# A change to a kernel

A Trainium2 kernel in raw Bass. Each change is traced through the code before it is run; then its result is given, and at the end why.

## The inputs

The reference program's inputs, by name, type and shape:

~~~text
x: float32 [2, 2048, 512]
condB_tauraws: float32 [2]
cond_256: float32 [2, 128]
condB_bn2: float32 [2]
cond_1024: float32 [2, 512]
itok_B_0_30: int32 [2]
itok_B_0_8: int32 [2]
itok_B_0_7: int32 [2]
L0_cond_tau_ctx: float32 []
L0_cond_Wg: float32 [512, 1024]
L0_cond_bg: float32 [512]
L0_cond_Wn1: float32 [128, 512]
L0_cond_bn1: float32 [128]
L0_cond_Wsoma: float32 [512, 512]
L0_cond_bsoma: float32 [512]
L0_cond_Wtemp: float32 [512, 512]
L0_cond_btemp: float32 [512]
L0_cond_Wout: float32 [512, 512]
L0_cond_gamma: float32 [512]
L0_cond_beta: float32 [512]
L1_cond_W: float32 [32, 512, 512]
L1_cond_b: float32 [32, 512]
L2_cond_W1: float32 [10, 512, 128]
L2_cond_b1: float32 [10, 128]
L2_cond_W2: float32 [10, 128, 512]
L2_cond_b2: float32 [10, 512]
L2_cond_gamma: float32 [10, 512]
L2_cond_beta: float32 [10, 512]
L3_cond_weight: float32 [8, 512, 512]
L3_cond_bias: float32 [8, 512]
~~~

## The kernel

This version passes the check below. Parts that the changes do not touch are left out, as marked.

~~~python
from contextlib import ExitStack
import concourse.bass as bass
from concourse import mybir
P = 128
BLK = 512
ALU = mybir.AluOpType
ACT = mybir.ActivationFunctionType
F32 = mybir.dt.float32
F32R = mybir.dt.float32r
I32 = mybir.dt.int32
EPS = 1e-5
def after(engine, semaphore, count):
    if not isinstance(count, int) or count > 0:
        engine.wait_ge(semaphore, count)
def residual_chain_kernel(nc: bass.Bass, t: dict, out: bass.AP):
    B, SEQ, E = t["x"].shape
    NC = E // P
    NBLK = B * SEQ // BLK
    PER_SEQ = SEQ // BLK
    TILES = BLK // P
    D = t["condB_tauraws"].shape[0]
# ... lines 22 to 24 left out
    x_tiles = t["x"].rearrange("b (n p) e -> (b n) p e", p=P)
    out_tiles = out.rearrange("b (n p) e -> (b n) p e", p=P)
    x1_tiles = nc.dram_tensor("x1_scratch", (NBLK * TILES, P, E), F32, kind="Internal").ap()
    with ExitStack() as ctx:
        def sb(name, shape, dt=F32):
            return ctx.enter_context(nc.sbuf_tensor(name, shape, dt))
        def sem(name):
            return ctx.enter_context(nc.semaphore(name))
# ... lines 33 to 37 left out
        wn2_h, wn2_l = sb("wn2_h", [P, D, P], F32R), sb("wn2_l", [P, D, P], F32R)
        x_tok = sb("x_tok", [P, 2, E])
# ... lines 40 to 44 left out
        h_h, h_l = sb("h_h", [P, BLK], F32R), sb("h_l", [P, BLK], F32R)
        mod = sb("mod", [P, D, BLK])
        soma = sb("soma", [P, NC, BLK])
# ... lines 48 to 54 left out
        gamma_row = sb("gamma_row", [P, E])
        ident = sb("ident", [P, P])
        names = ["bg", "bsoma", "btemp", "beta0"]
        cols = {n: sb("col_" + n, [P, NC]) for n in names}
        col_bn1 = sb("col_bn1", [P, 1])
        col_bn2 = sb("col_bn2", [P, D])
        col_wn2 = sb("col_wn2", [P, D])
        blend = sb("blend", [P, D, NC])
        dblend = sb("dblend", [P, D, NC])
        w_blend = sb("w_blend", [P, D, NC])
        taus = sb("taus", [P, 1 + D])
# ... lines 66 to 76 left out
        idx = sb("idx", [1, 8], I32)
        pt = [ctx.enter_context(nc.psum_tensor(f"pt{i}", [P, 512], F32)) for i in range(2)]
# ... lines 79 to 87 stand in the diff
        setup_done = sem("setup_done")
        consts_v = sem("consts_v")
        consts_a = sem("consts_a")
        w_turned = sem("w_turned")
        w_hi = sem("w_hi")
        w_lo = sem("w_lo")
        tx_done, h1_mm, soma_mm, mod_mm, z_mm, wt_mm, wo_mm = (
            sem(n) for n in ("tx_done", "h1_mm", "soma_mm", "mod_mm", "z_mm", "wt_mm", "wo_mm"))
        xcopy, ctx_hi, h1_gelu, h1_hi, soma_g, mod_t, z_t, weighed, temp_hi, gate_t, s_hi = (
            sem(n) for n in ("xcopy", "ctx_hi", "h1_gelu", "h1_hi", "soma_g", "mod_t", "z_t",
                             "weighed", "temp_hi", "gate_t", "s_hi"))
        xlo, ctx_scan, ctx_carry, ctx_lo, h1_lo, s_prod, s_lo, gated, prods, traces, tr_carry = (
            sem(n) for n in ("xlo", "ctx_scan", "ctx_carry", "ctx_lo", "h1_lo", "s_prod", "s_lo",
                             "gated", "prods", "traces", "tr_carry"))
        blended, temp_lo, ln_stats, ln_mv, ln_centred, x1_ready = (
            sem(n) for n in ("blended", "temp_lo", "ln_stats", "ln_mv", "ln_centred", "x1_ready"))
        pool_step, ln_rstd = sem("pool_step"), sem("ln_rstd")
        y_in = [sem(f"y_in{s}") for s in range(2)]
        out_done = [sem(f"out_done{s}") for s in range(2)]
        (ty_done, l1_mm, tn_done, w1_mm, xx_mm, l3_mm) = (
            sem(n) for n in ("ty_done", "l1_mm", "tn_done", "w1_mm", "xx_mm", "l3_mm"))
        (y_hi, x2_hi, x2_all, relu_done, hid_hi, n2_act, n2_dve, x3_hi) = (
            sem(n) for n in ("y_hi", "x2_hi", "x2_all", "relu_done", "hid_hi", "n2_act", "n2_dve", "x3_hi"))
        (y_lo, x2_lo, hid_lo, ln2_stats, ln2_mv, x3_sum, x3_lo, out_ready) = (
            sem(n) for n in ("y_lo", "x2_lo", "hid_lo", "ln2_stats", "ln2_mv", "x3_sum", "x3_lo",
                             "out_ready"))
        ln2_rstd = sem("ln2_rstd")
        setup_v, stats_seen = sem("setup_v"), sem("stats_seen")
        l1_hi, l1_lo, l2_hi, l2_lo, l3_hi, l3_lo = (
            sem(n) for n in ("l1_hi", "l1_lo", "l2_hi", "l2_lo", "l3_hi", "l3_lo"))
        l1_eye, l3_eye, l3_turned, bias_mm, bias_done = (
            sem(n) for n in ("l1_eye", "l3_eye", "l3_turned", "bias_mm", "bias_done"))
# ... lines 120 to 135 left out
        def tile_of(tiles, i, j):
            return tiles[bass.ds(i * TILES + j, 1)].rearrange("a p e -> (a p) e")
# ... lines 138 to 145 left out
        ]
# ... lines 147 to 158 stand in the diff
                _, src, raw = L0W[n]
                if n == 3:
                    sp.wait_ge(w_turned, W_BEFORE[2])
                if n in (4, 5):
# ... lines 163 to 168 stand in the diff
                    src = tile_of(x1_tiles, 0, j)
                else:
                    src = tile_of(x_tiles, i, j)
                sp.dma_start(x_tok[:, j % 2, :], src).then_inc(x_in[j % 2], 16)
            def load_again(j, k):
                after(sp, x1_out[k % 2], (j * 2 + k // 2) * 16)
                sp.dma_start(x_again[:, k % 2, :], tile_of(x_tiles, j, k)).then_inc(again_in[k % 2], 16)
# ... lines 176 to 187 stand in the diff
                j = i - 1
                load_x(i + 1, 0)
                load_x(i + 1, 1)
                load_again(j, 0)
                load_again(j, 1)
                if weights:
                    weights()
                load_x(i + 1, 2)
                load_x(i + 1, 3)
                store_x1(j, 0)
                store_x1(j, 1)
                load_again(j, 2)
                load_again(j, 3)
                store_x1(j, 2)
                store_x1(j, 3)
# ... lines 203 to 208 left out
            sp.wait_ge(w_turned, W_BEFORE[5] + W_COUNT[5])
# ... lines 210 to 212 left out
            sp.wait_ge(idx_in, 48)
# ... lines 214 to 223 left out
            with nc.allow_non_contiguous_dma(reason="bias columns, a few hundred words"):
                for b in range(B):
                    sp.dma_start(seq["b1"][:, b, :], cols_of(t["L1_cond_b"], cat(b))).then_inc(lw_in[b], 16)
                    sp.dma_start(seq["lb1"][:, b, 0:1], cols_of(t["L2_cond_b1"], lang(b))).then_inc(lw_in[b], 16)
                    for n, src in (("b2", "L2_cond_b2"), ("gamma2", "L2_cond_gamma"), ("beta2", "L2_cond_beta")):
                        sp.dma_start(seq[n][:, b, :], cols_of(t[src], lang(b))).then_inc(lw_in[b], 16)
            def load_l1(b, half):
                src = t["L1_cond_W"][bass.ds(cat(b), 1)].rearrange("a (k p) o -> p (a k) o", p=P)
                sp.dma_start(l1_raw[b][half], src[:, 2 * half:2 * half + 2, :]).then_inc(l1_in[b], 16)
# ... lines 233 to 282 left out
            for done, count in ((l1_hi, NC), (l1_lo, NC), (bias_mm, 1)):
                sp.wait_ge(done, count)
            load_b3(0)
            load_b3(1)
            def second_l3():
                for done, count in ((l1_hi, 2 * NC), (l1_lo, 2 * NC), (bias_mm, 2)):
                    sp.wait_ge(done, count)
# ... lines 290 to 293 left out
            def step2(i, prev, nxt):
                if nxt:
                    load_y(i + 1, 0)
                    load_y(i + 1, 1)
                    load_y(i + 1, 2)
                if prev:
                    store_out(i - 1, 0)
                if nxt:
                    load_y(i + 1, 3)
                if prev:
                    store_out(i - 1, 1)
                    store_out(i - 1, 2)
                    store_out(i - 1, 3)
            second_l3()
            step2(1, True, True)
            second_l2()
            with sp.Fori(2, NBLK - 1) as i:
                step2(i, True, True)
            step2(NBLK - 1, True, False)
            step2(NBLK, True, False)
            for s in range(2):
# ... lines 315 to 338 stand in the diff
            pool.wait_ge(pool_step, 5)
# ... lines 340 to 355 left out
            def x_lo_part(i, k):
                tok = slice(k * P, (k + 1) * P)
                pool.wait_ge(xcopy, i * TILES + (k + 1))
                if k == 0:
                    pool.wait_ge(z_mm, i * NC)
                nc.gpsimd.tensor_tensor(x_l[:, :, tok], x_t[:, :, tok], x_h[:, :, tok].bitcast(F32),
                                        ALU.subtract).then_inc(xlo, 1)
# ... lines 363 to 395 left out
            def adapter_lo(b):
                pool.wait_ge(l2_hi, b * 2 + 1)
                wh, wl = w1_w(b)
                nc.gpsimd.tensor_tensor(wl, l2_raw[b][:, 0, :].rearrange("p (k a) -> p k a", k=NC),
                                        wh.bitcast(F32), ALU.subtract).then_inc(l2_lo, 1)
                pool.wait_ge(l2_hi, b * 2 + 2)
                wh, wl = w2_w(b)
                nc.gpsimd.tensor_tensor(wl, l2_raw[b][:, 1, :], wh.bitcast(F32), ALU.subtract).then_inc(l2_lo, 1)
# ... lines 404 to 435 left out
        def _(pe):
            def product(acc, pairs, start=True, stop=True):
                n = len(pairs)
                for q, (ah, al, bh, bl) in enumerate(pairs):
                    nc.tensor.matmul(acc, ah, bh, start=start and q == 0, stop=False)
                    nc.tensor.matmul(acc, ah, bl, start=False, stop=False)
                    last = nc.tensor.matmul(acc, al, bh, start=False, stop=stop and q == n - 1)
                return last
            def turn(acc, sources, stop=True):
                for q, src in enumerate(sources):
                    last = nc.tensor.matmul(acc[:, q * P:(q + 1) * P], src, ident[:, :], is_transpose=True,
                                            start=(q == 0), stop=stop and (q == 3), skip_group_check=True)
# ... lines 448 to 457 stand in the diff
                        pe.wait_ge(w_lo, c - 3)
                    pieces = ([raw[:, 0, out_cols(q)] for q in range(4)] if n == 0 else
                              [raw[:, q, out_cols(k)] for q in range(4)])
                    turn(pm[c % 4], pieces).then_inc(w_turned, 1)
            def ready(n):
# ... lines 463 to 480 stand in the diff
                    else:
                        after(pe, z_t, i * NC + (m - 1))
# ... lines 483 to 511 stand in the diff
                    o = out_cols(m)
                    nc.tensor.matmul(pm[m][:, :], wt_h[:, c, o], t_h[:, c, :], start=(c == 0), stop=False)
                    nc.tensor.matmul(pm[m][:, :], wt_h[:, c, o], t_l[:, c, :], start=False, stop=False)
                    last = nc.tensor.matmul(pm[m][:, :], wt_l[:, c, o], t_h[:, c, :], start=False,
# ... lines 516 to 529 stand in the diff
                        part(c, m)
            def out_product(j, k):
                if k == 0:
                    pe.wait_ge(gate_t, j * NC + NC)
                    pe.wait_ge(s_hi, j * NC + NC)
                    pe.wait_ge(s_lo, j * NC + NC)
                tok = out_cols(k)
                product(pm[k][:, :], [(s_h[:, c, tok], s_l[:, c, tok], wo_h[:, c, :], wo_l[:, c, :])
                                      for c in range(NC)]).then_inc(wo_mm, 1)
            def step(i):
                temp_product(i - 1)
                h1_product(i)
                soma_product(i)
                mod_product(i)
                z_product(i)
                for k in range(TILES):
# ... lines 546 to 571 stand in the diff
                pe.wait_ge(l1_eye, (b + 1) * NC)
# ... lines 573 to 577 left out
                for m in range(NC):
                    for c in range(NC):
                        last = nc.tensor.matmul(pc[1][:, 2 * m:2 * m + 1], l1_chunk(b, c)[:, out_cols(m)],
                                                cols["beta0"][:, c:c + 1], start=(c == 0), stop=(c == NC - 1))
                last.then_inc(bias_mm, 1)
            def turn_l3(b, k, bank):
# ... lines 584 to 587 left out
                turn(bank, [l3_raw[:, q, out_cols(k)] for q in range(4)]).then_inc(l3_turned, 1)
            def turn_y(i, k, shared=False):
# ... lines 590 to 595 left out
                turn(pt[k % 2], [x_tok[:, k % 2, out_cols(c)] for c in range(NC)]).then_inc(ty_done, 1)
            def l1_product(i, b, m):
# ... lines 598 to 607 left out
                o = out_cols(m)
                wh, wl = l1_w(b)
# ... lines 610 to 615 stand in the diff
                product(pc[0][:, :], [(wh[:, c, :], wl[:, c, :], c_h[:, c, :], c_l[:, c, :])
                                      for c in range(NC)]).then_inc(w1_mm, 1)
            def xx_product(i, b, k):
# ... lines 619 to 623 left out
                tok = out_cols(k)
# ... lines 625 to 630 left out
            def turn_n2(j, chunks):
                for c in chunks:
# ... lines 633 to 638 left out
                    turn(pt[c % 2], [stage_a[:, k, out_cols(c)] for k in range(TILES)]).then_inc(tn_done, 1)
# ... lines 640 to 653 left out
            def step2(i, b, bp, nxt, weights=False):
# ... lines 655 to 684 left out
            temp_product(NBLK - 1)
            pe.wait_ge(l1_hi, NC)
            pe.wait_ge(l1_lo, NC)
# ... lines 688 to 690 left out
            for k in range(TILES):
                out_product(NBLK - 1, k)
            l1_product(0, 0, 2)
# ... lines 694 to 701 stand in the diff
            pe.wait_ge(l3_hi, NC)
# ... lines 703 to 710 left out
            step2(1, 0, 0, True, weights=True)
            pe.wait_ge(l3_hi, 2 * NC)
# ... lines 713 to 720 stand in the diff
            step2(NBLK - 1, 1, 1, False)
            l3_product(NBLK - 2, 1, 3)
            turn_n2(NBLK - 1, range(NC))
            for k in range(TILES):
# ... lines 725 to 732 stand in the diff
                    nc.scalar.activation(hi, pm[c % 4][:, :], ACT.Identity, scale=W_SCALE[n]).then_inc(w_hi, 1)
            def copy_x(i, k):
                tok = slice(k * P, (k + 1) * P)
                act.wait_ge(tx_done, i * TILES + (k + 1))
# ... lines 737 to 739 left out
                src = pt[k % 2][:, :].rearrange("p (c q) -> p c q", c=NC)
                nc.scalar.activation(x_h[:, :, tok], src, ACT.Identity)
                nc.scalar.activation(x_t[:, :, tok], src, ACT.Identity).then_inc(xcopy, 1)
            def context_hi(i, c):
                if c == 0:
                    after(act, z_mm, i * NC)
                act.wait_ge(ctx_scan, i * NC + (c + 1))
                nc.scalar.activation(c_h[:, c, :], ctx_t[:, c % 2, :], ACT.Identity).then_inc(ctx_hi, 1)
            def hidden(i):
                act.wait_ge(h1_mm, i + 1)
                after(act, h1_lo, i)
                nc.scalar.activation(h1[:, :], pt[0][:, :], ACT.Gelu, bias=col_bn1[:, 0:1]).then_inc(h1_gelu, 1)
                act.wait_ge(h1_gelu, i + 1)
                after(act, mod_mm, i * D)
                nc.scalar.activation(h_h[:, :], h1[:, :], ACT.Identity).then_inc(h1_hi, 1)
            def gate_tanh(j, m):
                act.wait_ge(wt_mm, j * NC + (m + 1))
                after(act, s_lo, j * NC + (m - 1))
                nc.scalar.activation(gate[:, m % 2, :], pm[m][:, :], ACT.Tanh, bias=cols["btemp"][:, m:m + 1],
                                     scale=0.5).then_inc(gate_t, 1)
# ... lines 760 to 772 left out
            def soma_gelu(i, m):
                act.wait_ge(soma_mm, i * NC + (m + 1))
                after(act, s_prod, i * NC + (m - 3))
                nc.scalar.activation(soma[:, m, :], pc[m % 2][:, :], ACT.Gelu,
                                     bias=cols["bsoma"][:, m:m + 1]).then_inc(soma_g, 1)
            def mod_tanh(i):
# ... lines 779 to 785 stand in the diff
                after(act, temp_lo, i * NC + (m - 1))
                nc.scalar.activation(tr1[:, m % 2, :], pc[m % 2][:, :], ACT.Tanh, bias=cols["bg"][:, m:m + 1],
                                     scale=0.5).then_inc(z_t, 1)
            def weigh(i, m):
                act.wait_ge(traces, (i * NC + (m + 1)) * D)
                act.wait_ge(tr_carry, (i * NC + (m + 1)) * D)
                nc.scalar.activation(tr0[:, m % 2, :], tr0[:, m % 2, :], ACT.Identity,
                                     scale=w_blend[:, 0, m:m + 1]).then_inc(weighed, 1)
            def temporal_hi(i, m):
# ... lines 795 to 804 stand in the diff
                copy_x(i + 1, 0)
                weigh(i, 3)
                copy_x(i + 1, 1)
# ... lines 808 to 814 stand in the diff
                context_hi(i, 0)
                soma_gelu(i, 1)
                context_hi(i, 1)
                context_hi(i, 2)
# ... lines 819 to 847 stand in the diff
                act.wait_ge(l1_eye, (b + 1) * NC)
                for k in range(NC):
                    nc.scalar.activation(l1_w(b)[0][:, k, :], l1_chunk(b, k), ACT.Identity).then_inc(l1_hi, 1)
            def adapter_hi(b):
                act.wait_ge(l2_in[b], 32)
                nc.scalar.activation(w1_w(b)[0], l2_raw[b][:, 0, :].rearrange("p (k a) -> p k a", k=NC),
                                     ACT.Identity).then_inc(l2_hi, 1)
                nc.scalar.activation(w2_w(b)[0], l2_raw[b][:, 1, :], ACT.Identity).then_inc(l2_hi, 1)
# ... lines 856 to 867 left out
            def x2_parts(i, b, m):
# ... lines 869 to 873 left out
                nc.scalar.activation(x_t[:, m, :], pc[m % 2][:, :], ACT.Identity,
                                     bias=seq["b1b2"][:, b, m:m + 1]).then_inc(x2_hi, 1)
            def x2_beta(i, b, m):
                after(act, x3_sum, i * NC + (m - 3))
                act.wait_ge(x2_hi, i * NC + (m + 1))
                nc.scalar.activation(soma[:, m, :], x_t[:, m, :], ACT.Identity,
                                     bias=seq["beta_b2"][:, b, m:m + 1]).then_inc(x2_all, 1)
# ... lines 881 to 884 left out
            def relu_part(i, b):
                act.wait_ge(w1_mm, i + 1)
                after(act, hid_lo, i)
                nc.scalar.activation(h1[:, :], pc[0][:, :], ACT.Relu, bias=seq["lb1"][:, b, 0:1]).then_inc(relu_done, 1)
                act.wait_ge(relu_done, i + 1)
                after(act, xx_mm, i * TILES)
                nc.scalar.activation(h_h[:, :], h1[:, :], ACT.Identity).then_inc(hid_hi, 1)
            def normalise(i, k):
                act.wait_ge(ln2_rstd, i + 1)
# ... lines 894 to 900 stand in the diff
                x2_parts(i, b, 1)
                x3_hi_part(i - 1, 2)
                x3_hi_part(i - 1, 3)
# ... lines 904 to 909 stand in the diff
                x2_beta(i, b, 1)
                relu_part(i, b)
                if nxt:
                    copy_y(i + 1, 2)
                x2_beta(i, b, 2)
                if nxt:
                    copy_y(i + 1, 3)
                x2_beta(i, b, 3)
                if weights:
                    subject_hi(1, 0, pt[1])
                    subject_hi(1, 1, pc[1])
                normalise(i, 0)
                normalise(i, 1)
                if weights:
                    subject_hi(1, 2, pt[1])
                    subject_hi(1, 3, pc[1])
# ... lines 926 to 941 left out
            act.wait_ge(l2_lo, 2)
# ... lines 943 to 948 left out
            step2(1, 0, True, weights=True)
# ... lines 950 to 957 stand in the diff
                x3_hi_part(NBLK - 1, m)
        @block.vector
# ... lines 960 to 967 stand in the diff
                    nc.vector.scalar_tensor_tensor(lo, pm[c % 4][:, :], W_SCALE[n], f32(hi), ALU.mult,
                                                   ALU.subtract).then_inc(w_lo, 1)
            def x_lo_part(i, k):
                tok = slice(k * P, (k + 1) * P)
                dve.wait_ge(xcopy, i * TILES + k + 1)
                after(dve, z_mm, i * NC)
                nc.vector.tensor_tensor(x_l[:, :, tok], x_t[:, :, tok], f32(x_h[:, :, tok]),
                                        ALU.subtract).then_inc(xlo, 1)
# ... lines 976 to 985 left out
            def split_context(i, c):
# ... lines 987 to 993 stand in the diff
                scan_context(i, 1)
                carry_context(i, 0)
                split_context(i, 0)
# ... lines 997 to 1002 stand in the diff
                carry_context(i, 3)
                split_context(i, 3)
            def hidden_lo(i):
                dve.wait_ge(h1_hi, i + 1)
                after(dve, mod_mm, i * D)
                nc.vector.tensor_tensor(h_l[:, :], h1[:, :], f32(h_h[:, :]), ALU.subtract).then_inc(h1_lo, 1)
            def gate_soma(j, m):
                dve.wait_ge(gate_t, j * NC + (m + 1))
                dve.wait_ge(soma_g, j * NC + (m + 1))
# ... lines 1012 to 1031 left out
            def modulate(i, m):
                dve.wait_ge(gated, i * NC + (m + 1))
                dve.wait_ge(mod_t, i * D + D)
# ... lines 1035 to 1038 left out
            def scan_traces(i, m):
                after(dve, tr_carry, (i * NC + (m - 3)) * D)
                for d, tr in enumerate((tr0, tr1)):
                    dve.wait_ge(prods, i * (D * NC) + (m * D + d + 1))
# ... lines 1043 to 1045 left out
                for d, tr in enumerate((tr0, tr1)):
                    dve.wait_ge(traces, i * (D * NC) + (m * D + d + 1))
# ... lines 1048 to 1053 left out
            def temporal_lo(i, m):
                after(dve, wt_mm, i * NC)
# ... lines 1056 to 1076 stand in the diff
                scan_traces(i, 3)
            def norm_stats(j, k):
                dve.wait_ge(wo_mm, j * TILES + (k + 1))
                after(dve, ln_mv, j * TILES + (k - 3))
                nc.vector.bn_stats(stats[:, k, :], pm[k][:, :]).then_inc(ln_stats, 1)
                dve.wait_ge(ln_stats, j * TILES + (k + 1))
# ... lines 1083 to 1086 left out
                nc.vector.scalar_tensor_tensor(normed[:, k % 2, :], pm[k][:, :], mv[:, k, 0:1], gamma_row[:, :],
# ... lines 1088 to 1094 left out
            def tail(i):
# ... lines 1096 to 1101 left out
                norm_stats(j, 2)
                norm_sum(j, 1)
# ... lines 1104 to 1113 stand in the diff
            nc.vector.memset(carry[:, :, :], 0.0).then_inc(setup_v, 1)
# ... lines 1115 to 1130 stand in the diff
                                    ALU.add).then_inc(setup_v, 1)
            dve.wait_ge(setup_v, 7 + B + D)
            dve.wait_ge(setup_done, 1)
            for d in range(D):
                nc.vector.tensor_scalar(wn2_h[:, d, :], ident[:, :], 0.0, col_wn2[:, d:d + 1], ALU.mult,
                                        ALU.add).then_inc(setup_v, 1)
            dve.wait_ge(setup_v, 7 + B + 2 * D)
# ... lines 1138 to 1154 stand in the diff
                dve.wait_ge(bias_mm, b + 1)
                dve.wait_ge(lw_in[b], 16 * 5)
                share = pc[1][:, 0:2 * NC].rearrange("p (c q) -> p c q", q=2)[:, :, 0]
                nc.vector.tensor_tensor(seq["b1"][:, b, :], share, seq["b1"][:, b, :], ALU.add).then_inc(setup_v, 1)
                dve.wait_ge(setup_v, 7 + B + 2 * D + b + 1)
# ... lines 1160 to 1177 left out
            def x3_sum_part(j, b, m):
# ... lines 1179 to 1183 left out
                nc.vector.scalar_tensor_tensor(gate[:, m % 2, :], pt[m % 2][:, :], seq["gamma2"][:, b, m:m + 1],
                                               soma[:, m, :], ALU.mult, ALU.add).then_inc(x3_sum, 1)
# ... lines 1186 to 1190 left out
            def hid_lo_part(i):
                dve.wait_ge(hid_hi, i + 1)
                nc.vector.tensor_tensor(h_l[:, :], h1[:, :], f32(h_h[:, :]), ALU.subtract).then_inc(hid_lo, 1)
            def output(j, b, k):
# ... lines 1195 to 1197 left out
                nc.vector.tensor_tensor(ctx_t[:, k % 2, :], bank[:, :], mod[:, b, :], ALU.add).then_inc(out_ready, 1)
# ... lines 1199 to 1209 left out
            def step2(i, b, bp, nxt, weights=False):
# ... lines 1211 to 1313 left out
~~~

## The check

Each version is built for the chip and then run in the instruction-level simulator with its race detector on. The run must end, and the outputs must be finite and agree with the reference within bounds. A version can fail by a data race, a semaphore race, a deadlock, NaN or inf, wrong values, a read of memory that it has not written, or a refusal by the build. The simulator fills memory that was never written with NaN and refuses most reads of bytes that still belong to an earlier tile.

## Change 1, to the kernel above

~~~diff
--- before.py
+++ after.py
@@ -79,9 +79,10 @@
         pc = [ctx.enter_context(nc.psum_tensor(f"pc{i}", [P, 512], F32)) for i in range(2)]
         pm = [ctx.enter_context(nc.psum_tensor(f"pm{i}", [P, 512], F32)) for i in range(4)]
         x_in = [sem(f"x_in{s}") for s in range(2)]
+        first_in = [sem(f"first_in{s}") for s in range(2)]
         again_in = [sem(f"again_in{s}") for s in range(2)]
         x1_out = [sem(f"x1_out{s}") for s in range(2)]
-        small_in = sem("small_in")
+        small_in, wide_in = sem("small_in"), sem("wide_in")
         weight_in = [sem(f"weight_in{n}") for n in range(6)]
         idx_in = sem("idx_in")
         l1_in, l2_in, l3_in, lw_in = ([sem(f"{n}{b}") for b in range(B)] for n in ("l1_in", "l2_in", "l3_in", "lw_in"))
@@ -147,12 +148,15 @@
         W_COUNT = [1, 4, 4, 4, 4, 4]
         W_SCALE = [1.0, 1.0, 1.0, 1.0, 1.0, 0.5]
         W_BEFORE = [sum(W_COUNT[:n]) for n in range(6)]
+        W4_AFTER = [[0, 1], [2], [3], []]
         def w_dest(n, k):
             if n == 0:
                 return (w[:, :, :].rearrange("p a b -> p (a b)") for w in (wn1_h, wn1_l))
             h, lo, at = [None, (ws_h, ws_l, 0), (wg_h, wg_l, 0), (wg_h, wg_l, NC), (wt_h, wt_l, 0),
                          (wo_h, wo_l, 0)][n]
             return h[:, at + k, :], lo[:, at + k, :]
+        def x_first(j):
+            return x_tok[:, j, :] if j < 2 else soma[:, j - 2, :]
         @block.sync
         def _(sp):
             def load_weight(n):
@@ -163,6 +167,10 @@
                     sp.wait_ge(w_turned, W_BEFORE[n])
                 sp.dma_start(raw[:, :, :], src).then_inc(weight_in[n], 16)
             def load_x(i, j):
+                if isinstance(i, int) and i == 0:
+                    loaded = x_in[j] if j < 2 else first_in[j - 2]
+                    sp.dma_start(x_first(j), tile_of(x_tiles, 0, j)).then_inc(loaded, 16)
+                    return
                 after(sp, tx_done, i * TILES + (j - 1))
                 if isinstance(i, int) and i == NBLK:
                     sp.wait_ge(x1_out[j % 2], (j // 2 + 1) * 16)
@@ -176,12 +184,17 @@
             def store_x1(j, k):
                 sp.wait_ge(x1_ready, j * TILES + k + 1)
                 sp.dma_start(tile_of(x1_tiles, j, k), x_again[:, k % 2, :]).then_inc(x1_out[k % 2], 16)
-            load_x(0, 0)
-            load_x(0, 1)
+            for j in range(TILES):
+                load_x(0, j)
             load_weight(0)
             load_weight(1)
-            load_x(0, 2)
-            load_x(0, 3)
+            with nc.allow_non_contiguous_dma(reason="bias columns, a few hundred words"):
+                sp.dma_start(col_bn1[:, :], t["L0_cond_bn1"].rearrange("(p k) -> p k", k=1)).then_inc(small_in, 16)
+                for n, src in (("bsoma", "L0_cond_bsoma"), ("bg", "L0_cond_bg"),
+                               ("btemp", "L0_cond_btemp"), ("beta0", "L0_cond_beta")):
+                    sp.dma_start(cols[n][:, :], t[src].rearrange("(k p) -> p k", p=P)).then_inc(small_in, 16)
+                for d in range(D):
+                    sp.dma_start(blend[:, d, :], t["cond_1024"][d, :].rearrange("(k p) -> p k", p=P)).then_inc(small_in, 16)
             load_weight(2)
             load_weight(3)
             def step(i, weights=None):
@@ -315,24 +328,18 @@
                 sp.wait_ge(out_done[s], 16 * 2 * NBLK)
         @block.gpsimd
         def _(pool):
-            with nc.allow_non_contiguous_dma(reason="bias columns, a few hundred words"):
-                for n, src in (("bg", "L0_cond_bg"), ("bsoma", "L0_cond_bsoma"),
-                               ("btemp", "L0_cond_btemp"), ("beta0", "L0_cond_beta")):
-                    pool.dma_start(cols[n][:, :], t[src].rearrange("(k p) -> p k", p=P)).then_inc(small_in, 16)
-                pool.dma_start(col_bn1[:, :], t["L0_cond_bn1"].rearrange("(p k) -> p k", k=1)).then_inc(small_in, 16)
-                pool.dma_start(col_wn2[:, :], t["cond_256"].rearrange("d p -> p d")).then_inc(small_in, 16)
-                for d in range(D):
-                    pool.dma_start(blend[:, d, :], t["cond_1024"][d, :].rearrange("(k p) -> p k", p=P)).then_inc(small_in, 16)
-                pool.dma_start(col_bn2[:, :], t["condB_bn2"].partition_broadcast(P)).then_inc(small_in, 16)
-                pool.dma_start(taus[:, 0:1], t["L0_cond_tau_ctx"].partition_broadcast(P)).then_inc(small_in, 16)
-                pool.dma_start(taus[:, 1:1 + D], t["condB_tauraws"].partition_broadcast(P)).then_inc(small_in, 16)
-                pool.dma_start(gamma_row[:, :], t["L0_cond_gamma"].partition_broadcast(P)).then_inc(small_in, 16)
-            for n, src in enumerate(("itok_B_0_30", "itok_B_0_8", "itok_B_0_7")):
-                pool.dma_start(idx[0:1, 2 * n:2 * n + 2], t[src].rearrange("(a k) -> a k", a=1)).then_inc(idx_in, 16)
             nc.gpsimd.memset(ident[:, :], 0.0).then_inc(pool_step, 1)
             pool.wait_ge(pool_step, 1)
             nc.gpsimd.affine_select(out=ident[:, :], in_=ident[:, :], compare_op=ALU.not_equal, fill=1.0,
                                     base=0, pattern=[[-1, P]], channel_multiplier=1).then_inc(setup_done, 1)
+            with nc.allow_non_contiguous_dma(reason="bias columns, a few hundred words"):
+                pool.dma_start(col_wn2[:, :], t["cond_256"].rearrange("d p -> p d")).then_inc(wide_in, 16)
+                pool.dma_start(col_bn2[:, :], t["condB_bn2"].partition_broadcast(P)).then_inc(wide_in, 16)
+                pool.dma_start(taus[:, 0:1], t["L0_cond_tau_ctx"].partition_broadcast(P)).then_inc(wide_in, 16)
+                pool.dma_start(taus[:, 1:1 + D], t["condB_tauraws"].partition_broadcast(P)).then_inc(wide_in, 16)
+                pool.dma_start(gamma_row[:, :], t["L0_cond_gamma"].partition_broadcast(P)).then_inc(wide_in, 16)
+            for n, src in enumerate(("itok_B_0_30", "itok_B_0_8", "itok_B_0_7")):
+                pool.dma_start(idx[0:1, 2 * n:2 * n + 2], t[src].rearrange("(a k) -> a k", a=1)).then_inc(idx_in, 16)
             eps, minus_half, minus_three, half = (const[:, q, :] for q in range(4))
             for c, value in ((eps, EPS), (minus_half, -0.5), (minus_three, -3.0), (half, 0.5)):
                 nc.gpsimd.memset(c, value).then_inc(pool_step, 1)
@@ -448,10 +455,10 @@
                 return last
             def out_cols(m):
                 return slice(m * P, (m + 1) * P)
-            def prepare(n):
+            def prepare(n, chunks):
                 pe.wait_ge(weight_in[n], 16)
                 raw = L0W[n][2]
-                for k in range(W_COUNT[n]):
+                for k in chunks:
                     c = W_BEFORE[n] + k
                     if c >= 4:
                         pe.wait_ge(w_hi, c - 3)
@@ -463,18 +470,22 @@
                 pe.wait_ge(w_hi, W_BEFORE[n] + W_COUNT[n])
                 pe.wait_ge(w_lo, W_BEFORE[n] + W_COUNT[n])
             def turn_x(i, k):
-                pe.wait_ge(x_in[k % 2], (i * 2 + (k // 2 + 1)) * 16)
-                if k == 0:
-                    after(pe, h1_gelu, i)
+                if isinstance(i, int) and i == 0:
+                    pe.wait_ge(x_in[k] if k < 2 else first_in[k - 2], 16)
+                else:
+                    pe.wait_ge(x_in[k % 2], (i * 2 + k // 2) * 16)
+                if k < 2:
+                    after(pe, mod_t, i * D + (k + 1 - D))
                 if k >= 2:
                     pe.wait_ge(xcopy, i * TILES + (k - 1))
-                turn(pt[k % 2], [x_tok[:, k % 2, out_cols(c)] for c in range(NC)]).then_inc(tx_done, 1)
+                src = x_first(k) if isinstance(i, int) and i == 0 else x_tok[:, k % 2, :]
+                turn(pt[k % 2], [src[:, out_cols(c)] for c in range(NC)]).then_inc(tx_done, 1)
             def h1_product(i):
                 pe.wait_ge(xcopy, i * TILES + TILES)
                 pe.wait_ge(xlo, i * TILES + TILES)
                 product(pt[0][:, :], [(wn1_h[:, c, :], wn1_l[:, c, :], x_h[:, c, :], x_l[:, c, :])
                                       for c in range(NC)]).then_inc(h1_mm, 1)
-            def soma_product(i):
+            def soma_product(i, after_chunk=None):
                 for m in range(NC):
                     if m >= 2:
                         pe.wait_ge(soma_g, i * NC + (m - 1))
@@ -483,29 +494,34 @@
                     o = out_cols(m)
                     product(pc[m % 2][:, :], [(ws_h[:, c, o], ws_l[:, c, o], x_h[:, c, :], x_l[:, c, :])
                                               for c in range(NC)]).then_inc(soma_mm, 1)
+                    if after_chunk:
+                        after_chunk(m)
             def mod_product(i):
                 pe.wait_ge(h1_hi, i + 1)
                 pe.wait_ge(h1_lo, i + 1)
                 for d in range(D):
-                    pe.wait_ge(soma_g, i * NC + (3 + d))
-                    product(pc[d][:, :], [(wn2_h[:, d, :], wn2_l[:, d, :], h_h[:, :], h_l[:, :])]).then_inc(mod_mm, 1)
-            def z_product(i):
+                    product(pt[d][:, :], [(wn2_h[:, d, :], wn2_l[:, d, :], h_h[:, :], h_l[:, :])]).then_inc(mod_mm, 1)
+            def z_product(i, first=False):
                 for m in range(NC):
                     if m < 2:
-                        pe.wait_ge(mod_t, i * D + (m + 1))
+                        pe.wait_ge(soma_g, i * NC + (3 + m))
                     else:
                         pe.wait_ge(z_t, i * NC + (m - 1))
                     o = out_cols(m)
                     product(pc[m % 2][:, :],
                             [(wg_h[:, c, o], wg_l[:, c, o], x_h[:, c, :], x_l[:, c, :]) for c in range(NC)],
                             stop=False)
+                    if first and m == 0:
+                        ready(3)
                     if m == 0:
                         pe.wait_ge(ctx_hi, i * NC + NC)
                         pe.wait_ge(ctx_lo, i * NC + NC)
                     product(pc[m % 2][:, :],
                             [(wg_h[:, NC + c, o], wg_l[:, NC + c, o], c_h[:, c, :], c_l[:, c, :])
                              for c in range(NC)], start=False).then_inc(z_mm, 1)
-            def temp_product(j):
+                    if first:
+                        prepare(4, W4_AFTER[m])
+            def temp_product(j, halves=(0, 1)):
                 def part(c, m):
                     if c == 0:
                         after(pe, ln_centred, j * TILES + (m - 3))
@@ -516,14 +532,14 @@
                                             stop=(c == NC - 1))
                     if c == NC - 1:
                         last.then_inc(wt_mm, 1)
-                for c in (0, 1):
+                for c in (0, 1) if 0 in halves else ():
                     pe.wait_ge(temp_hi, j * NC + (c + 1))
                     pe.wait_ge(temp_lo, j * NC + (c + 1))
                     for m in range(NC - 1):
                         part(c, m)
-                for c in (0, 1):
+                for c in (0, 1) if 0 in halves else ():
                     part(c, NC - 1)
-                for c in (2, 3):
+                for c in (2, 3) if 1 in halves else ():
                     pe.wait_ge(temp_hi, j * NC + (c + 1))
                     pe.wait_ge(temp_lo, j * NC + (c + 1))
                     for m in range(NC):
@@ -546,26 +562,35 @@
                     out_product(i - 1, k)
                     turn_x(i + 1, k)
             pe.wait_ge(setup_done, 1)
-            prepare(0)
             for k in range(TILES):
                 turn_x(0, k)
-            prepare(1)
+            prepare(0, [0])
+            prepare(1, range(NC))
             ready(0)
             h1_product(0)
             ready(1)
-            soma_product(0)
-            prepare(2)
-            prepare(3)
+            soma_product(0, lambda m: prepare(2 + m // 2, [m % 2 * 2, m % 2 * 2 + 1]))
             pe.wait_ge(consts_v, 1 + D)
             mod_product(0)
-            ready(3)
-            z_product(0)
-            for k in range(TILES):
-                turn_x(1, k)
-            prepare(4)
-            prepare(5)
+            ready(2)
+            z_product(0, first=True)
+            turn_x(1, 0)
+            turn_x(1, 1)
+            ready(4)
+            temp_product(0, [0])
+            turn_x(1, 2)
+            turn_x(1, 3)
+            temp_product(0, [1])
+            h1_product(1)
+            soma_product(1)
+            pe.wait_ge(gate_t, NC)
+            prepare(5, range(NC))
+            mod_product(1)
+            z_product(1)
             ready(5)
-            step(1)
+            for k in range(TILES):
+                out_product(0, k)
+                turn_x(2, k)
             with pe.Fori(2, NBLK) as i:
                 step(i)
             def beta_product(b):
@@ -610,6 +635,9 @@
                 product(pc[m % 2][:, :], [(wh[:, c, o], wl[:, c, o], x_h[:, c, :], x_l[:, c, :])
                                           for c in range(NC)]).then_inc(l1_mm, 1)
             def w1_product(i, b):
+                if isinstance(i, int):
+                    pe.wait_ge(l2_hi, b * 2 + 2)
+                    pe.wait_ge(l2_lo, b * 2 + 2)
                 pe.wait_ge(x2_hi, i * NC + NC)
                 pe.wait_ge(x2_lo, i * NC + NC)
                 wh, wl = w1_w(b)
@@ -694,8 +722,6 @@
             l1_product(0, 0, 3)
             turn_l3(0, 0, pt[0])
             turn_l3(0, 1, pt[1])
-            pe.wait_ge(l2_hi, 2)
-            pe.wait_ge(l2_lo, 2)
             w1_product(0, 0)
             turn_l3(0, 2, pt[0])
             turn_l3(0, 3, pt[1])
@@ -713,8 +739,8 @@
             pe.wait_ge(l3_lo, 2 * NC)
             with pe.Fori(2, PER_SEQ) as i:
                 step2(i, 0, 0, True)
-            for done, count in ((l1_hi, 2 * NC), (l1_lo, 2 * NC), (l2_hi, 4), (l2_lo, 4)):
-                pe.wait_ge(done, count)
+            pe.wait_ge(l1_hi, 2 * NC)
+            pe.wait_ge(l1_lo, 2 * NC)
             step2(PER_SEQ, 1, 0, True)
             with pe.Fori(PER_SEQ + 1, NBLK - 1) as i:
                 step2(i, 1, 1, True)
@@ -725,8 +751,8 @@
                 l3_product(NBLK - 1, 1, k)
         @block.scalar
         def _(act):
-            def prepare(n):
-                for k in range(W_COUNT[n]):
+            def prepare(n, chunks):
+                for k in chunks:
                     c = W_BEFORE[n] + k
                     hi, _ = w_dest(n, k)
                     act.wait_ge(w_turned, c + 1)
@@ -779,7 +805,7 @@
                 for d in range(D):
                     act.wait_ge(mod_mm, i * D + (d + 1))
                     after(act, prods, i * (D * NC))
-                    nc.scalar.activation(mod[:, d, :], pc[d][:, :], ACT.Tanh, bias=col_bn2[:, d:d + 1],
+                    nc.scalar.activation(mod[:, d, :], pt[d][:, :], ACT.Tanh, bias=col_bn2[:, d:d + 1],
                                          scale=0.5).then_inc(mod_t, 1)
             def z_tanh(i, m):
                 act.wait_ge(z_mm, i * NC + (m + 1))
@@ -795,10 +821,14 @@
                 after(act, wt_mm, i * NC)
                 act.wait_ge(blended, i * NC + (m + 1))
                 nc.scalar.activation(t_h[:, m, :], tr0[:, m % 2, :], ACT.Identity).then_inc(temp_hi, 1)
-            def trace_part(i):
+            def trace_part(i, first=False):
                 z_tanh(i, 0)
+                if first:
+                    prepare(4, W4_AFTER[0])
                 for m in range(NC - 1):
                     z_tanh(i, m + 1)
+                    if first:
+                        prepare(4, W4_AFTER[m + 1])
                     weigh(i, m)
                     temporal_hi(i, m)
             def trace_end(i):
@@ -808,7 +838,7 @@
                 temporal_hi(i, 3)
                 copy_x(i + 1, 2)
                 copy_x(i + 1, 3)
-            def step(i):
+            def step(i, first=False):
                 gates(i - 1)
                 hidden(i)
                 soma_gelu(i, 0)
@@ -819,29 +849,35 @@
                 soma_gelu(i, 2)
                 context_hi(i, 3)
                 soma_gelu(i, 3)
+                if first:
+                    prepare(5, range(NC))
                 mod_tanh(i)
                 trace_part(i)
                 trace_end(i)
-            prepare(0)
             for k in range(TILES):
                 copy_x(0, k)
+            prepare(0, [0])
+            prepare(1, range(NC))
             act.wait_ge(consts_v, 1)
             nc.scalar.activation(alpha[:, :], taus[:, :], ACT.Tanh, scale=-0.5).then_inc(consts_a, 1)
             nc.scalar.activation(w_blend[:, :, :], dblend[:, :, :], ACT.Tanh, scale=0.5).then_inc(consts_a, 1)
-            prepare(1)
             hidden(0)
-            for m in range(NC):
-                soma_gelu(0, m)
-            prepare(2)
-            prepare(3)
-            for c in range(NC):
-                context_hi(0, c)
+            soma_gelu(0, 0)
+            prepare(2, [0, 1])
+            context_hi(0, 0)
+            context_hi(0, 1)
+            soma_gelu(0, 1)
+            prepare(2, [2, 3])
+            context_hi(0, 2)
+            context_hi(0, 3)
+            soma_gelu(0, 2)
+            prepare(3, [0, 1])
+            soma_gelu(0, 3)
+            prepare(3, [2, 3])
             mod_tanh(0)
-            trace_part(0)
+            trace_part(0, first=True)
             trace_end(0)
-            prepare(4)
-            prepare(5)
-            step(1)
+            step(1, first=True)
             with act.Fori(2, NBLK) as i:
                 step(i)
             def linear_hi(b):
@@ -894,7 +930,7 @@
                 after(act, tn_done, i * NC)
                 nc.scalar.activation(stage_a[:, k, :], pm[k][:, :], ACT.Identity, bias=nbias[:, k:k + 1],
                                      scale=rstd[:, k:k + 1]).then_inc(n2_act, 1)
-            def step2(i, b, nxt, weights=False):
+            def step2(i, b, nxt, weights=False, adapter=False):
                 x2_parts(i, b, 0)
                 x3_hi_part(i - 1, 0)
                 x3_hi_part(i - 1, 1)
@@ -904,6 +940,8 @@
                 x2_parts(i, b, 2)
                 x2_beta(i, b, 0)
                 x2_parts(i, b, 3)
+                if adapter:
+                    adapter_hi(1)
                 if nxt:
                     copy_y(i + 1, 0)
                     copy_y(i + 1, 1)
@@ -950,8 +988,8 @@
             act.wait_ge(bias_done, 2)
             with act.Fori(2, PER_SEQ) as i:
                 step2(i, 0, True)
-            adapter_hi(1)
-            with act.Fori(PER_SEQ, NBLK - 1) as i:
+            step2(PER_SEQ, 1, True, adapter=True)
+            with act.Fori(PER_SEQ + 1, NBLK - 1) as i:
                 step2(i, 1, True)
             step2(NBLK - 1, 1, False)
             for m in range(NC):
@@ -960,8 +998,8 @@
         def _(dve):
             def f32(ap):
                 return ap.bitcast(F32)
-            def prepare(n):
-                for k in range(W_COUNT[n]):
+            def prepare(n, chunks):
+                for k in chunks:
                     c = W_BEFORE[n] + k
                     hi, lo = w_dest(n, k)
                     dve.wait_ge(w_hi, c + 1)
@@ -987,7 +1025,7 @@
                 dve.wait_ge(ctx_hi, i * NC + (c + 1))
                 nc.vector.tensor_tensor(c_l[:, c, :], ctx_t[:, c % 2, :], f32(c_h[:, c, :]),
                                         ALU.subtract).then_inc(ctx_lo, 1)
-            def context(i):
+            def context(i, hidden=True):
                 dve.wait_ge(xcopy, i * TILES + TILES)
                 after(dve, z_mm, i * NC)
                 scan_context(i, 0)
@@ -997,6 +1035,8 @@
                 scan_context(i, 2)
                 carry_context(i, 1)
                 split_context(i, 1)
+                if hidden:
+                    hidden_lo(i)
                 scan_context(i, 3)
                 carry_context(i, 2)
                 split_context(i, 2)
@@ -1056,21 +1096,27 @@
                 dve.wait_ge(temp_hi, i * NC + (m + 1))
                 nc.vector.tensor_tensor(t_l[:, m, :], tr0[:, m % 2, :], f32(t_h[:, m, :]),
                                         ALU.subtract).then_inc(temp_lo, 1)
-            def trace_part(i):
+            def trace_part(i, first=False):
                 gate_x(i, 0)
                 modulate(i, 0)
                 scan_traces(i, 0)
+                if first:
+                    prepare(4, W4_AFTER[0])
                 gate_x(i, 1)
                 blend_traces(i, 0)
                 modulate(i, 1)
                 temporal_lo(i, 0)
                 scan_traces(i, 1)
+                if first:
+                    prepare(4, W4_AFTER[1])
                 gate_x(i, 2)
                 blend_traces(i, 1)
                 modulate(i, 2)
                 temporal_lo(i, 1)
                 scan_traces(i, 2)
                 gate_x(i, 3)
+                if first:
+                    prepare(4, W4_AFTER[2])
                 blend_traces(i, 2)
                 modulate(i, 3)
                 temporal_lo(i, 2)
@@ -1104,10 +1150,11 @@
                 norm_stats(j, 3)
                 norm_sum(j, 2)
                 norm_sum(j, 3)
-            def step(i):
+            def step(i, first=False):
                 gates(i - 1)
                 context(i)
-                hidden_lo(i)
+                if first:
+                    prepare(5, range(NC))
                 trace_part(i)
                 tail(i)
             nc.vector.memset(keep[:, :], 1.0).then_inc(setup_v, 1)
@@ -1115,16 +1162,18 @@
             dve.wait_ge(setup_v, 2)
             for b in range(B + 1):
                 nc.vector.memset(keep[:, b * PER_SEQ:b * PER_SEQ + 1], 0.0).then_inc(setup_v, 1)
-            dve.wait_ge(small_in, 16 * 12)
+            for k in range(TILES):
+                x_lo_part(0, k)
+            prepare(0, [0])
+            prepare(1, range(NC))
+            dve.wait_ge(small_in, 16 * 7)
+            dve.wait_ge(wide_in, 16 * 5)
             for d in range(D):
                 nc.vector.tensor_tensor(dblend[:, d, :], blend[:, d, :], blend[:, 1 - d, :],
                                         ALU.subtract).then_inc(setup_v, 1)
             nc.vector.tensor_scalar(cols["bg"][:, :], cols["bg"][:, :], 0.5, None, ALU.mult).then_inc(setup_v, 1)
             nc.vector.tensor_scalar(cols["btemp"][:, :], cols["btemp"][:, :], 0.5, None, ALU.mult).then_inc(setup_v, 1)
             nc.vector.tensor_scalar(col_bn2[:, :], col_bn2[:, :], 0.5, None, ALU.mult).then_inc(consts_v, 1)
-            prepare(0)
-            for k in range(TILES):
-                x_lo_part(0, k)
             dve.wait_ge(consts_a, 2)
             nc.vector.tensor_scalar(alpha[:, :], alpha[:, :], 0.5, 0.5, ALU.mult, ALU.add).then_inc(setup_v, 1)
             nc.vector.tensor_scalar(w_blend[:, :, :], w_blend[:, :, :], 0.125, 0.125, ALU.mult,
@@ -1138,17 +1187,15 @@
             for d in range(D):
                 nc.vector.tensor_scalar(wn2_l[:, d, :], f32(wn2_h[:, d, :]), -1.0, col_wn2[:, d:d + 1], ALU.mult,
                                         ALU.add).then_inc(consts_v, 1)
-            prepare(1)
             hidden_lo(0)
-            prepare(2)
-            prepare(3)
-            context(0)
-            trace_part(0)
+            prepare(2, [0, 1])
+            context(0, hidden=False)
+            prepare(2, [2, 3])
+            prepare(3, range(NC))
+            trace_part(0, first=True)
             blend_traces(0, 3)
             temporal_lo(0, 3)
-            prepare(4)
-            prepare(5)
-            step(1)
+            step(1, first=True)
             with dve.Fori(2, NBLK) as i:
                 step(i)
             def biases(b):
~~~

### Trace

1. The hunks in order.
- `first_in[2]` and `wide_in` are new semaphores.
- `W4_AFTER = [[0,1],[2],[3],[]]` and `x_first` are new; tiles 2 and 3 of block 0 land in `soma[:,0,:]` and `soma[:,1,:]`.
- Sync: four unconditional `load_x(0, j)`; seven small column loads move here on `small_in`.
- Pool: ident is built first; five loads go on `wide_in`.
- PE: `prepare` takes chunks. `turn_x` has new waits and a new source. `mod_product` moves from `pc[d]` to `pt[d]`. `z_product` and `temp_product` are split and blocks 0 and 1 are peeled. The l2 waits move into `w1_product`.
- ACT: `mod_tanh` reads `pt[d]`; startup is reordered; `adapter_hi(1)` moves into `step2(PER_SEQ)`.
- DVE: `hidden_lo` moves into `context`; startup is reordered; the column wait is split.

2. Does `soma` as a landing place collide? `soma` is [P, NC, BLK] with NC*P = E and BLK = 512. `turn` reads four 128-column slices, so E is 512 and the widths match. The first compute writer is `soma_gelu(0,0)`, behind `soma_mm >= 1`. That matmul follows `turn_x(0,2)` and `turn_x(0,3)` on PE, and the Trainium skill's TensorE page states that matmuls start and complete in program order. It closes.

3. x_in counts. Block 0 gives `x_in[k]` 16 and `first_in[k-2]` 16, one DMA each. For i=1 the wait is `(i*2 + k//2)*16`: k=0 needs 32 (one from block 0, one from block 1); k=2 needs 48. For i=2, k=0 it is 64, with loads 1+2+1 = 4. `load_x(1,0)` waits `tx_done >= 3` and `load_x(1,1)` waits 4, while `x_tok[0]` and `x_tok[1]` were read at turns 1 and 2. Counts agree.

4. Column loads. D is 2, since `blend[:, 1 - d, :]` pairs two rows. Sync posts 1+4+2 = 7; Pool posts 5; DVE waits `16 * 7` and `16 * 5`, the full totals. ACT reads `col_bn1` and `taus` after `consts_v >= 1`, which DVE posts behind both waits. `setup_v`: 2, then B+1, then D+2, then 2, giving 7+B+D, the constant waited on. It closes.

5. Does `mod` in `pt` collide? `pt[0]`: `h1_hi >= i+1` follows the Gelu read. `pt[1]`: `h1_product` waits `xcopy >= i*4+4`, so `copy_x(i,3)` has read it. Next writers: `turn_x(1,0)` waits `mod_t >= 1`, `turn_x(1,1)` waits 2, `turn_x(2,0)` waits 3. Each covers the Tanh read of its own bank. For `pc`, z m=0 waits `soma_g >= 3`, m=1 waits 4: the last readers of `pc[0]` and `pc[1]`. No bank is shared in time.

6. Startup cycles, chunks 0 to 12.
- PE turns c=0..4; c=4 needs `w_hi`, `w_lo` >= 1, which ACT and DVE post before any constant wait.
- After soma m=0, c=5,6 need 2 and 3. After m=1, c=7,8 need 4 and 5. All come from `prepare(0)` and `prepare(1)`.
- After m=2, c=9,10 need `w_lo` 6 and 7; DVE reaches exactly 7 with `prepare(2, [0, 1])` before `context(0)`.
- After m=3, c=11,12 need 8 and 9. DVE posts these after `context`, which needs `ctx_hi` 4; ACT posts `context_hi(0,3)` before `soma_gelu(0,2)`.
- `mod_product(0)` needs `h1_lo` 1, posted before `prepare(2)`.

7. `prepare(4)` inside `z_product(0)`.
- c=13,14 (`pm[1]`, `pm[2]`) need 10 and 11; `prepare(3)` is complete on DVE before its trace part.
- c=15 needs 12, and c=16 after z m=2 needs `w_lo` 13; DVE posts it after `scan_traces(0, 0)`, which needs only `z_t` 1.
- ACT's order `z_tanh 0, [0,1], z_tanh 1, [2], weigh 0, temporal_hi 0, z_tanh 2, [3]` asks `z_mm` 3 and `temp_lo` 1 before its last chunk. DVE posts `temp_lo` 1 without chunk 3.
- These three queues form no cycle.

8. Is weight 4 loaded in time? PE waits `weight_in[4]` after z m=0, now before `turn_x(1,0)`; formerly it waited after all four. If sync issued `load_weight(4)` after `load_x(1,2)`, that load waits `tx_done >= 5`, which PE would never reach. If it stands before that, only `w_turned >= 13` is needed and PE meets it. The calls for weights 4 and 5 and for `load_x(1, …)` are in left-out lines 203–208, so this cannot be decided from the printed lines. In `step(1)` the `weights()` slot stands after `load_x(2,1)`, hence after `tx_done >= 8`: weight 4 there would hang. For weight 5 the `tx_done >= 8` alone would be met, since PE reaches `turn_x(1,3)` before `prepare(5)`.

9. Peeled block 1. `ready(4)` precedes `temp_product(0,[0])`, so the `pm` banks are free. The halves [0] and [1] cover c=0..3 for each m once, with `start=(c == 0)`. `pe.wait_ge(gate_t, NC)` covers the Tanh reads of `pm` before c=17..20; those need `w_lo` 14 to 17, all posted. ACT and DVE run `prepare(5)` after gates and context, neither of which needs weight 5. `ready(5)` guards `out_product`.

10. `hidden_lo` inside `context`: `hidden(i)` precedes ACT's context copies, and the split before it needs only `ctx_hi` 2, posted between `soma_gelu` 1 and 2. No cycle.

11. Second phase. `w1_product(PER_SEQ, 1)` has an int i, so it waits `l2_hi` and `l2_lo` >= 4. In the PE loops i is a register, and the earlier int call already passed those counts. ACT posts `l2_hi` 3 and 4 after `x2_parts(…,3)` and before `relu_part`, which is what needs `w1_mm`. Pool's position of `adapter_lo(1)` is left out.

12. Weighing. Printed counts, banks and buffers close. The riskiest new wait is PE's `weight_in[4]` inside `z_product(0)`: a hang if weight 4 is queued behind `load_x(1,2)`. No printed line shows that order, so the forecast is a pass, with deadlock as the rival. For the riskiest new memory access, `mod` in `pt[d]`, the closing line is `after(pe, mod_t, i * D + (k + 1 - D))`.

Verdict before the run: it passes the check (chance of passing: 62 in 100).

### Result

The version passed the check.

## Why change 1 passed

A near version failed with a semaphore race:

~~~text
SemaphoreRace: PE (I-990) waits for semaphore $100 x_in0 >= 16, which can be met by SP (I-52) (incremented it to 16) and also by SP (I-54) (incremented it to 32): on hardware the wait may pass after either.
~~~

From that version to this one (the hunks that bear on the fault; 14 others are left out):

~~~diff
--- before.py
+++ after.py
@@ -80,4 +80,5 @@
         pm = [ctx.enter_context(nc.psum_tensor(f"pm{i}", [P, 512], F32)) for i in range(4)]
         x_in = [sem(f"x_in{s}") for s in range(2)]
+        first_in = [sem(f"first_in{s}") for s in range(2)]
         again_in = [sem(f"again_in{s}") for s in range(2)]
         x1_out = [sem(f"x1_out{s}") for s in range(2)]
@@ -167,5 +169,6 @@
             def load_x(i, j):
                 if isinstance(i, int) and i == 0:
-                    sp.dma_start(x_first(j), tile_of(x_tiles, 0, j)).then_inc(x_in[j % 2], 16)
+                    loaded = x_in[j] if j < 2 else first_in[j - 2]
+                    sp.dma_start(x_first(j), tile_of(x_tiles, 0, j)).then_inc(loaded, 16)
                     return
                 after(sp, tx_done, i * TILES + (j - 1))
@@ -461,7 +471,10 @@
                 pe.wait_ge(w_lo, W_BEFORE[n] + W_COUNT[n])
             def turn_x(i, k):
-                pe.wait_ge(x_in[k % 2], (i * 2 + (k // 2 + 1)) * 16)
-                if k == 0:
-                    after(pe, h1_gelu, i)
+                if isinstance(i, int) and i == 0:
+                    pe.wait_ge(x_in[k] if k < 2 else first_in[k - 2], 16)
+                else:
+                    pe.wait_ge(x_in[k % 2], (i * 2 + k // 2) * 16)
+                if k < 2:
+                    after(pe, mod_t, i * D + (k + 1 - D))
                 if k >= 2:
                     pe.wait_ge(xcopy, i * TILES + (k - 1))
~~~

The place that could most easily have broken is the first four x loads. All four are now issued at once, without the `tx_done` wait that used to separate the second load of a parity from the first.

In the near version all of them post on `x_in[j % 2]`, so tiles 0 and 2 both add 16 to `x_in0` with nothing between them. PE's wait for 16 can then be met by either DMA, which is what the message says of SP (I-52) and SP (I-54).

The passing version writes `loaded = x_in[j] if j < 2 else first_in[j - 2]`, and PE waits `pe.wait_ge(x_in[k] if k < 2 else first_in[k - 2], 16)`: one increment per semaphore in block 0. Later blocks use `(i * 2 + k // 2) * 16`: 32 and 48 for block 1. There `after(sp, tx_done, i * TILES + (j - 1))` holds each load until the previous tile of that parity has been turned, so two are never in flight on one semaphore.

The rule is in the message and also in the Trainium skill's DMA page: two DMAs in flight must not share a semaphore on which a wait stands for the first of them alone, because engine completions of the later one can fill the earlier one's count.

On a chip. No chip run of this version is shown, and a pass in the simulator leaves that open.

The trace in hindsight. Step 3 decided it: it gives "`x_in[k]` 16 and `first_in[k-2]` 16, one DMA each" and recounts 32, 48 and 64 correctly. It checks totals and buffer reuse but does not say that the split is what stops two unordered increments on one semaphore. Step 7 is false in one place: chunk 16 needs `w_lo` 13, which DVE posts at the end of `prepare(3, range(NC))`, before `trace_part(0, first=True)`, not after `scan_traces(0, 0)`. The wait is met earlier than the step says, so its finding of no cycle stands. Step 8 rested on left-out lines, the calls for weights 4 and 5 and for `load_x(1, …)`; the run's end settles its doubt, no hang there. Step 11 left the place of `adapter_lo(1)` open; the pass settles that too.

To carry over. When a change issues several DMAs at once that earlier waits kept apart, check that no wait asks for only part of the increments in flight on one semaphore, besides checking that the waited totals add up. `small_in` and `wide_in` are shared by several DMAs, but DVE waits for their full totals.
